# A change to a kernel

A Trainium2 kernel in raw Bass. Each change is traced through the code before it is run; then its result is given, and at the end why.

## The inputs

From the reference program:

~~~python
kernel_name = 'mk_vit_tower_cls_d4_tok_img256_r4_59f81b'
~~~

The reference program's inputs, by name, type and shape:

~~~text
x: float32 [16, 64, 64, 64]
cls_tok: float32 [1, 1, 64]
L0_tok_Wq: float32 [64, 64]
L0_tok_bq: float32 [64]
L0_tok_Wk: float32 [64, 64]
L0_tok_bk: float32 [64]
L0_tok_Wv: float32 [64, 64]
L0_tok_bv: float32 [64]
L0_tok_Wo: float32 [64, 64]
L0_tok_bo: float32 [64]
L0_attn_w_qkv: float32 [1536, 64]
L0_attn_w_out: float32 [64, 512]
L0_attn_b_out: float32 [64]
L0_ffn_sW1: float32 [64, 64]
L0_ffn_sb1: float32 [64]
L0_ffn_sW2: float32 [64, 128]
L0_ffn_sb2: float32 [128]
L0_ffn_sW3: float32 [128, 64]
L0_ffn_sb3: float32 [64]
L0_ffn_eW1: float32 [4, 64, 128]
L0_ffn_eb1: float32 [4, 128]
L0_ffn_eW2: float32 [4, 128, 64]
L0_ffn_eb2: float32 [4, 64]
L0_ffn_eW3: float32 [4, 64, 64]
L0_ffn_eb3: float32 [4, 64]
L0_ffn_gW: float32 [64, 4]
L0_ffn_gb: float32 [4]
L1_attn_Wq: float32 [64, 256]
L1_attn_Wk: float32 [64, 256]
L1_attn_Wv: float32 [64, 256]
L1_attn_Wo: float32 [256, 64]
L1_attn_bo: float32 [64]
L1_ffn_Wq_pk: float32 [64, 512]
L1_ffn_pk_keys: float32 [2, 64, 8, 32]
L1_ffn_Wq: float32 [64, 512]
L1_ffn_keys_table: float32 [32768, 64]
L1_ffn_values_table: float32 [32768, 64]
L1_ffn_Wo: float32 [512, 64]
L2_attn_w_qkv: float32 [192, 64]
L2_attn_w_proj: float32 [64, 64]
L2_attn_b_proj: float32 [64]
L2_attn_rel_bias: float32 [127]
L2_ffn_W_gat: float32 [64, 16]
L2_ffn_att_src: float32 [4, 4]
L2_ffn_att_dst: float32 [4, 4]
L2_ffn_b_gat: float32 [16]
L2_ffn_ln_gamma: float32 [16]
L2_ffn_ln_beta: float32 [16]
L2_ffn_W1: float32 [4, 64, 128]
L2_ffn_b1: float32 [4, 128]
L2_ffn_W2: float32 [4, 128, 64]
L2_ffn_b2: float32 [4, 64]
L2_ffn_edge_index: int32 [2, 262144]
L3_attn_ln_gamma: float32 [64]
L3_attn_ln_beta: float32 [64]
L3_attn_W_qkv: float32 [768, 64]
L3_attn_W_gate: float32 [256, 64]
L3_attn_b_gate: float32 [256]
L3_attn_W_final: float32 [64, 256]
L3_attn_b_final: float32 [64]
L3_ffn_ln1_w: float32 [64]
L3_ffn_ln2_w: float32 [64]
L3_ffn_wq: float32 [64, 64]
L3_ffn_wk: float32 [32, 64]
L3_ffn_wv: float32 [32, 64]
L3_ffn_wo: float32 [64, 64]
L3_ffn_router_w: float32 [8, 64]
L3_ffn_w1: float32 [8, 170, 64]
L3_ffn_w2: float32 [8, 64, 170]
L3_ffn_w3: float32 [8, 170, 64]
~~~

## The kernel

This version passes the check below. Parts that the changes do not touch are left out, as marked.

~~~python
from contextlib import ExitStack, contextmanager
import numpy as np
import concourse.bass as bass
from concourse import mybir
F32 = mybir.dt.float32
BF16 = mybir.dt.bfloat16
U32 = mybir.dt.uint32
I32 = mybir.dt.int32
ALU = mybir.AluOpType
ACT = mybir.ActivationFunctionType
X = mybir.AxisListType.X
B, N, D = 16, 65, 64
T = B * N
IPC = 4
CH = IPC * N
NC = T // CH
NEG = -1.0e30
@contextmanager
def stage(nc, tag, *signals):
    sems = {s: nc.alloc_semaphore(f"{tag}_{s}") for s in signals}
    with ExitStack() as stack:
        def sb(name, shape, dt=F32):
            return stack.enter_context(nc.sbuf_tensor(f"{tag}_{name}", shape, dt))
        def ps(name, shape, dt=F32):
            return stack.enter_context(nc.psum_tensor(f"{tag}_{name}", shape, dt))
        yield sems, sb, ps
    nc.clear_and_free_semaphores(list(sems.values()))
    nc.all_engine_barrier()
def wait_alone(engine, signal, value, passed):
    engine.wait_ge(signal, value)
    engine.sem_inc(passed, 1)
# ... lines 32 to 86 stand in the diff
    nb = heads // per
    nq = wqk.shape[1]
    banks = heads // 4
    PROJ = 5 * N
    img = lambda t, m: t[:, m * N:(m + 1) * N] if isinstance(m, int) else t[:, bass.ds(m * N, N)]
    imgs = lambda t, m: t[:, :, m * N:(m + 1) * N] if isinstance(m, int) else t[:, :, bass.ds(m * N, N)]
    with stage(nc, tag, "x_copied", "kv_copied", "pads", "qk_made", "qk_saved", "v_made", "v_saved", "scores", "masked", "maxed",
# ... lines 94 to 112 left out
        with nc.Block() as block:
# ... lines 114 to 201 left out
            def _(act):
                C = nc.scalar.copy
                def save_qk(m, u):
                    if rope is None:
                        act.wait_ge(s["qk_made"], m + 1)
                        made = psA[u][:, 0:nq * N].rearrange("p (j n) -> p j n", n=N)
                        if not spread_q:
                            C(qx[:, u, :, 0, :], made[:, 0:nb, :])
                        for r in range(per):
                            rows = slice(r * hp, (r + 1) * hp)
                            to = qx[rows, u, :, r, :] if spread_q else kx[rows, u, :, r, 0:N]
                            last = C(to, made[rows, nq - nb:nq, :])
                        last.then_inc(s["qk_saved"], 1)
                def save_v(m, u):
                    act.wait_ge(s["v_made"], m + 1)
                    if spread_q:
                        v_of = vt[:, u, :].rearrange("n (b r two d) -> n b r two d", b=banks, two=2, d=hp)
                        turned = psS[0:N, u, :, :].rearrange("n b (r two c) -> n b r two c", two=2, c=128)
# ... lines 220 to 296 left out
                        V.scalar_tensor_tensor(mine, made, bo, mine, ALU.add, ALU.add).then_inc(s["added"], 1)
                    else:
                        V.tensor_tensor(mine, made, mine, ALU.add).then_inc(s["added"], 1)
# ... lines 300 to 316 left out
def linear_attention(nc, tag, x, h, wq, wkv, wo, bo):
    H, dh, two, nb = 8, 64, 2, 4
    with stage(nc, tag, "wsum", "wmean", "wcentered", "x_copied", "q_made", "kv_made", "q_saved", "squared", "sums",
               "eps", "root", "inverted", "kv_saved", "dots", "dots_saved", "out", "out_saved", "projected", "added") as (s, sb, ps):
        wmean = sb("wmean", [D, 2, 2 * H])
        eps_col = sb("eps", [N, 1])
        xb = sb("xb", [D, two, N])
        q = sb("q", [128, two, nb, N])
        sq = sb("sq", [N, two, 2 * H, dh])
        kv = sb("kv", [N, two, 2 * H, dh])
# ... lines 327 to 332 left out
        steps = B // two
# ... lines 334 to 336 left out
            def _(pool):
                nc.gpsimd.memset(eps_col[:, :], 1e-5).then_inc(s["eps"], 1)
                nc.gpsimd.memset(dots[:, :, :, :], 0.0).then_inc(s["eps"], 1)
                with pool.Fori(0, steps) as i:
                    for u in range(two):
                        nc.gpsimd.tensor_copy(xb[:, u, :], img(x, i, u)).then_inc(s["x_copied"], 1)
                    pool.wait_ge(s["added"], i * two + two)
# ... lines 344 to 412 left out
                        nc.vector.scalar_tensor_tensor(img(h, i, u), psKV[u][0:D, 1, 0:N], bo, img(h, i, u), ALU.add, ALU.add).then_inc(s["added"], 1)
def top2(nc, tag, wT, ident, E, mode, x=None, gw=None, gb=None, scores=None):
    gated = scores is None
    with stage(nc, tag, "logits", "chain", "ones", "tri", "shifted", "exped", "weights", "turned", "saved") as (s, sb, ps):
# ... lines 417 to 428 left out
        with nc.Block() as block:
            @block.gpsimd
            def _(pool):
                nc.gpsimd.memset(tri[:, :, :], 1.0).then_inc(s["ones"], 1)
                pool.wait_ge(s["ones"], 1)
                nc.gpsimd.affine_select(out=tri[:, :, :], in_=tri[:, :, :], compare_op=ALU.is_ge, fill=0.0, base=-1,
                                        pattern=[[1, E], [-1, E]], channel_multiplier=0).then_inc(s["tri"], 1)
            @block.tensor
            def _(pe):
                if gated:
                    for b in range(B):
                        mm = nc.tensor.matmul(logits_ps[:, b, :], x[:, b * N:(b + 1) * N], gw, start=True, stop=True)
                    mm.then_inc(s["logits"], 1)
                pe.wait_ge(s["weights"], 1)
                for b in range(B):
                    mm = nc.tensor.transpose(wT_ps[:, b // IPC, (b % IPC) * N:(b % IPC + 1) * N], z[:, b, :], ident[0:N, 0:N])
                mm.then_inc(s["turned"], 1)
            @block.scalar
            def _(act):
                for n in range(n_exp):
                    act.wait_ge(s["shifted"], n + 1)
                    if mode != "share" and n == n_exp - 1:
                        nc.scalar.activation(z[:, :, :], z[:, :, :], ACT.Exp).then_inc(s["exped"], 1)
                    else:
                        nc.scalar.activation(g[:, :, :], g[:, :, :], ACT.Exp).then_inc(s["exped"], 1)
                act.wait_ge(s["turned"], 1)
                nc.scalar.activation(wT[:, :].rearrange("e (c t) -> e c t", c=NC), wT_ps[:, :, 0:CH], ACT.Copy).then_inc(s["saved"], 1)
            @block.vector
            def _(dve):
                links = [0]
                def link(ins):
                    links[0] += 1
                    ins.then_inc(s["chain"], 1)
                    dve.wait_ge(s["chain"], links[0])
# ... lines 463 to 486 left out
                else:
                    link(V.tensor_reduce(st[:, 0, :], g[:, :, :], X, ALU.max))
                    V.tensor_tensor(z[:, :, :], g[:, :, :], wide(st[:, 0, :]), ALU.subtract).then_inc(s["shifted"], 1)
                    dve.wait_ge(s["exped"], n_exp)
                    link(V.scalar_tensor_tensor(z[:, :, :], rank[:, :, :], 2.0, z[:, :, :], ALU.is_lt, ALU.mult))
# ... lines 492 to 497 stand in the diff
    M = len(W1)
    with stage(nc, tag, "first", "first_saved", "second", "second_saved", "weight", "weighted", "sum", "added") as (s, sb, ps):
        h1 = sb("h1", [128, 2, CH])
        h2 = sb("h2", [128, 2, CH])
        hw = sb("hw", [128, 2, CH])
# ... lines 503 to 510 left out
        with nc.Block() as block:
            @block.tensor
            def _(pe):
                def first(n):
# ... lines 515 to 519 left out
                    nc.tensor.matmul(p1[n % 2][0:n1[m], 0:CH], W1[m], chunk(x, i), start=True, stop=True).then_inc(s["first"], 1)
                def last(n):
# ... lines 522 to 529 left out
                    src = (hw[0:n2[m], gated(i, m) % 2, :] if m else h2[0:n2[m], n % 2, :])
# ... lines 531 to 548 left out
            def _(act):
                for n, (i, m) in enumerate(place):
                    act.wait_ge(s["first"], n + 1)
                    if n >= 2:
                        act.wait_ge(s["second"], n - 1)
                    nc.scalar.activation(h1[0:n1[m], n % 2, :], p1[n % 2][0:n1[m], 0:CH], ACT.Relu, bias=b1[m]).then_inc(s["first_saved"], 1)
                    act.wait_ge(s["second"], n + 1)
                    if n >= 2 and place[n - 2][1]:
                        act.wait_ge(s["weighted"], gated(*place[n - 2]))
                    nc.scalar.activation(h2[0:n2[m], n % 2, :], p2[n % 2][0:n2[m], 0:CH], ACT.Relu, bias=b2[m]).then_inc(s["second_saved"], 1)
            @block.vector
            def _(dve):
                for n, (i, m) in enumerate(place):
                    if m:
                        k = gated(i, m)
                        dve.wait_ge(s["second_saved"], n + 1)
                        dve.wait_ge(s["weight"], k)
                        nc.vector.tensor_tensor(hw[0:n2[m], k % 2, :], h2[0:n2[m], n % 2, :], pw[k % 2][0:n2[m], 0:CH], ALU.mult).then_inc(s["weighted"], 1)
                    if m == M - 1:
                        dve.wait_ge(s["sum"], i + 1)
                        nc.vector.scalar_tensor_tensor(chunk(h, i), acc[:, 0:CH], sb3, chunk(h, i), ALU.add, ALU.add).then_inc(s["added"], 1)
PK = 16
NKEY = 64
TT = 104
# ... lines 573 to 585 stand in the diff
        sim2 = sb("sim2", [TT, G2, NKEY])
        top = sb("top", [TT, G2, PK])
        topi = sb("topi", [TT, G2, PK], U32)
        topf = sb("topf", [TT, G2, PK])
# ... lines 590 to 600 left out
        count = sb("count", [TT, PK])
        own = sb("own", [128, H])
        idxT = sb("idxT", [128, T + TG], U32)
        spread = sb("spread", [128, T, H])
        idx = [sb(f"idx{a}", [128, HG], U32) for a in range(2)]
# ... lines 606 to 622 stand in the diff
                P.affine_select(out=own[:, :], in_=own[:, :], compare_op=ALU.is_ge, fill=0.0, base=0, pattern=[[-PK, H]], channel_multiplier=1).then_inc(s["iota_i"], 1)
                pool.wait_ge(s["iota_i"], 2)
                P.affine_select(out=own[:, :], in_=own[:, :], compare_op=ALU.is_ge, fill=0.0, base=PK - 1, pattern=[[PK, H]], channel_multiplier=-1).then_inc(s["consts"], 1)
                pool.wait_ge(s["consts"], 1)
                with pool.Fori(0, T // TG) as n:
                    for a in range(2):
                        wait_alone(pool, s["staged"], n * 2 + (a + 1), s["passed"])
                        for k in range(HG):
                            P.indirect_dma_start(out=got[a * HG + k][:, :], out_offset=None, in_=table,
                                                 in_offset=bass.IndirectOffsetOnAxis(ap=idx[a][:, k:k + 1], axis=0)).then_inc(s[f"gathered{a}"], 16)
            @block.tensor
            def _(pe):
                M = nc.tensor.matmul
                for j in range(4):
                    for c in range(NC):
                        if j * NC + c >= 4:
                            pe.wait_ge(s["q_saved"], j * NC + c - 3)
                        M(psQ[:, (j * NC + c) % 4, 0:CH], wq[:, j, :], chunk(x, c), start=True, stop=True).then_inc(s["q"], 1)
                pe.wait_ge(s["q_saved"], 4 * NC)
                def score(t):
                    pe.wait_ge(s["q_tile"], t + 1)
                    for f in range(G2):
                        r, j = f % 4, f // 4
                        mm = M(psS[:, r, j * NKEY:(j + 1) * NKEY], qb[32 * r:32 * r + 32, j, :], keys[32 * r:32 * r + 32, j, :], start=True, stop=True)
                    mm.then_inc(s["sim"], 1)
                def turn(t):
# ... lines 649 to 655 stand in the diff
                        for a in range(2):
                            pe.wait_ge(s[f"gathered{a}"], (t * rounds + g) * (16 * HG) + 16 * HG)
                            for k in range(HG):
# ... lines 659 to 672 stand in the diff
                C = lambda out, in_: nc.scalar.activation(out, in_, ACT.Copy)
                for j in range(4):
                    for c in range(NC):
                        n = j * NC + c
                        act.wait_ge(s["q"], n + 1)
                        C(chunk(qT[:, j, :], c), psQ[:, n % 4, 0:CH]).then_inc(s["q_saved"], 1)
                act.wait_ge(s["q_saved"], 4 * NC)
                def score(t):
                    C(qb[:, :, :], qT[:, :, bass.ds(t * TT, TT)]).then_inc(s["q_tile"], 1)
# ... lines 682 to 691 left out
                    wait_alone(act, s["index_saved"], tiles, s["passed"])
# ... lines 693 to 711 left out
            def _(dve):
                V = nc.vector
                dve.wait_ge(s["consts"], 1)
                def score(t):
                    links = [0]
                    def link(ins):
                        links[0] += 1
                        ins.then_inc(s["chain"], 1)
                        wait_alone(dve, s["chain"], t * LINKS + links[0], s["passed"])
# ... lines 721 to 752 left out
                    if not isinstance(t, int) or t:
                        dve.wait_ge(s["turned"], t)
                    link(V.scalar_tensor_tensor(row[:, :, :], half_i[:, 1, :, :], float(NKEY), half_i[:, 0, :, :], ALU.mult, ALU.add))
                    V.tensor_tensor(row[:, :, :], row[:, :, :], head0[:, :, :], ALU.add)
                    V.tensor_tensor(wt[:, :, :], best[:, :, :], best[:, :, 0:1].to_broadcast([TT, H, PK]), ALU.subtract).then_inc(s["shifted"], 1)
                    dve.wait_ge(s["exped"], t + 1)
                    link(V.tensor_reduce(st[:, 0, :], wt[:, :, :], X, ALU.add))
                    link(V.reciprocal(st[:, 1, :], st[:, 0, :]))
                    V.tensor_tensor(wt[:, :, :], wt[:, :, :], st[:, 1, :].unsqueeze(2).to_broadcast([TT, H, PK]), ALU.mult).then_inc(s["rows_ready"], 1)
                    dve.wait_ge(s["index_saved"], t + 1)
                    V.tensor_tensor(spread[:, bass.ds(t * TT, TT), :], psT[:, 1, 0:TT].unsqueeze(2).to_broadcast([128, TT, H]),
                                    own[:, :].unsqueeze(1).to_broadcast([128, TT, H]), ALU.mult).then_inc(s["spread"], 1)
# ... lines 765 to 773 stand in the diff
        with nc.Block() as block:
            @block.tensor
            def _(pe):
                for n in range(2 * NC):
                    if n >= 4:
                        pe.wait_ge(s["saved"], n - 3)
                    nc.tensor.matmul(made[n % 4][:, 0:CH], wg[:, n // NC, :], chunk(x, n % NC), start=True, stop=True).then_inc(s["made"], 1)
            @block.scalar
            def _(act):
                for n in range(2 * NC):
                    act.wait_ge(s["made"], n + 1)
                    nc.scalar.activation(chunk(gate[:, n // NC, :], n % NC), made[n % 4][:, 0:CH], ACT.Sigmoid, bias=bg[:, n // NC:n // NC + 1]).then_inc(s["saved"], 1)
            @block.vector
            def _(dve):
                nc.vector.tensor_tensor(h[:, :], h[:, :], x[:, :], ALU.add).then_inc(s["added"], 1)
# ... lines 789 to 835 left out
            def _(act):
                for n in range(len(place)):
                    act.wait_ge(s["up"], n + 1)
                    if n >= 2:
                        act.wait_ge(s["product"], n - 1)
                    nc.scalar.activation(act_sb[:, n % 2, :, :], p1[n % 2][:, :, 0:CH], ACT.Silu).then_inc(s["silu"], 1)
# ... lines 842 to 862 left out
                        V.tensor_tensor(chunk(h, i), chunk(h, i), acc[:, 0:CH], ALU.add).then_inc(s["added"], 1)
def gelu_experts(nc, tag, x, h, wT, pick, w1, b1, w2, b2, experts, hid):
    place = [(i, e) for i in range(NC) for e in range(experts)]
    with stage(nc, tag, "weight", "up", "gelu", "weighted", "sum", "added") as (s, sb, ps):
# ... lines 867 to 871 left out
        with nc.Block() as block:
# ... lines 873 to 894 left out
            def _(act):
                for n, (i, e) in enumerate(place):
                    act.wait_ge(s["up"], n + 1)
                    if n >= 2:
                        act.wait_ge(s["weighted"], n - 1)
                    nc.scalar.activation(act_sb[:, n % 2, :], p1[n % 2][:, 0:CH], ACT.Gelu, bias=b1[:, e:e + 1]).then_inc(s["gelu"], 1)
            @block.vector
            def _(dve):
                for n, (i, e) in enumerate(place):
                    dve.wait_ge(s["gelu"], n + 1)
                    dve.wait_ge(s["weight"], n + 1)
                    nc.vector.tensor_tensor(hw[:, n % 2, :], act_sb[:, n % 2, :], pw[n % 2][:, 0:CH], ALU.mult).then_inc(s["weighted"], 1)
# ... lines 907 to 978 stand in the diff
                        if t >= 2:
                            pe.wait_ge(s["added"], r * NT + (t - 1))
                        for c in range(NC):
                            for k in range(ROUND):
                                mm = M(psC[0:TT, t % 2, c, 0:CH], hot[:, 0, k, t * TT:(t + 1) * TT], hot[:, 1, k, c * CH:(c + 1) * CH],
                                       start=(k == 0), stop=(k == ROUND - 1))
                        mm.then_inc(s["counted"], 1)
                    pe.wait_ge(s["added"], r * NT + NT)
                with pe.Fori(0, ROUNDS) as r:
                    round_(r)
                pe.wait_ge(s["flag_int"], 1)
# ... lines 990 to 993 left out
                for t in range(NT):
                    pe.wait_ge(s["loops"], NT)
                    if t >= 2:
                        pe.wait_ge(s["made"], t - 1)
                    for o in range(NT):
                        mm = nc.tensor.transpose(psC[0:TT, t % 2, o // 4, (o % 4) * TT:(o % 4 + 1) * TT], countT[:, o, t * TT:(t + 1) * TT], ident[0:TT, 0:TT])
                    mm.then_inc(s["turned"], 1)
            @block.vector
            def _(dve):
                links = [0]
                def link(ins):
# ... lines 1005 to 1038 stand in the diff
                    wait_alone(dve, s["rchain"], r * RLINKS + n, s["passed"])
                def round_(r):
                    rlink(r, 1, V.max(top[:, :], key[:, :]))
                    V.match_replace(key[:, :], top[:, :], key[:, :], 0.0)
                    rlink(r, 2, V.tensor_copy(top_u[:, 0, :], top[:, :]))
# ... lines 1044 to 1047 left out
                    for k in range(ROUND):
                        V.tensor_scalar(hot[:, 0, k, :], place[:, :], top_f[:, 0, k:k + 1], None, ALU.is_equal)
                        last = V.tensor_scalar(hot[:, 1, k, :], place[:, :], top_f[:, 1, k:k + 1], None, ALU.is_equal)
                    last.then_inc(s["round_hot"], 1)
                    for t in range(NT):
                        dve.wait_ge(s["counted"], r * NT + (t + 1))
# ... lines 1054 to 1060 stand in the diff
                V.tensor_scalar(flag[:, :], flag[:, :], 1.0, None, ALU.min).then_inc(s["flag"], 1)
                dve.wait_ge(s["flag_int"], 1)
                left = dve.value_load(flag_i[0:1, 0:1], min_val=0, max_val=1)
# ... lines 1064 to 1071 stand in the diff
                    dve.wait_ge(s["turned"], t + 1)
                    for lo, hi in ((0, 8), (8, NT)):
                        last = V.tensor_scalar(absent[:, t, lo * TT:hi * TT].rearrange("p (c n) -> p c n", n=min(4, hi - lo) * TT),
                                               psC[0:TT, t % 2, lo // 4:(hi + 3) // 4, 0:min(4, hi - lo) * TT], 0.5, NEG, ALU.is_lt, ALU.mult)
                    last.then_inc(s["made"], 1)
            @block.scalar
            def _(act):
                act.wait_ge(s["flag"], 2)
                nc.scalar.activation(flag_i[:, :], flag[:, :], ACT.Copy).then_inc(s["flag_int"], 1)
def graph_scores(nc, tag, x, wgat, att, att_col, rows, ident, pick, countT, absent, scores):
    K, E = 4, 4
    W = 32
    two = 2
    with stage(nc, tag, "zeros", "ones", "sel", "made", "saved", "chain", "spread", "maxed", "parts", "turned", "turned_saved",
# ... lines 1086 to 1091 left out
        zero = sb("zero", [TT, CH])
# ... lines 1093 to 1095 left out
        M = sb("m", [TT, NT, K])
# ... lines 1097 to 1104 left out
        sq = sb("sq", [N, B, K * E])
        st = sb("st", [N, 4, B])
        den = sb("den", [N, B, K])
        eps_col = sb("eps", [N, 1])
        psA = ps("banks", [128, 2, NC, 512])
        by_chunk = lambda t: t.rearrange("p (c n) -> p c n", c=NC)
        V = nc.vector
        with nc.Block() as block:
# ... lines 1113 to 1215 left out
            def _(dve):
                links = [0]
                def link(ins):
                    links[0] += 1
                    ins.then_inc(s["chain"], 1)
                    dve.wait_ge(s["chain"], links[0])
# ... lines 1222 to 1224 left out
                made = psA[0:TT, 1, 0, 0:NT * K * E].rearrange("p (t k e) -> p t k e", k=K, e=E)
# ... lines 1226 to 1287 left out
def pool_tokens(nc, tag, x_dram, h, wq, wk, wv, wo, cols, cls, ident):
    H, L, G, R, PAIRS = 8, 64, 64, 4, B // 2
    IH = 2 * H
    with stage(nc, tag, "loaded_even", "loaded_odd", "ones", "masks", "summed", "sums", "regrouped", "meaned", "q_made", "q_saved", "spread", "qk_made", "qk_saved",
# ... lines 1292 to 1308 left out
        psC = ps("c", [128, 2, 512])
        psA = ps("ka", [128, 2, 512])
        psS = ps("s", [128, 2, 512])
        psT = [ps(f"t{p}", [128, 512]) for p in range(2)]
        V = nc.vector
# ... lines 1314 to 1326 left out
        with nc.Block() as block:
            @block.sync
            def _(sp):
                for n in range(PAIRS):
                    if n >= 2:
                        sp.wait_ge(s["regrouped"], (n - 1) * 8)
                    sp.dma_start(x[:, n % 2, :], x_dram[2 * n:2 * n + 2].rearrange("i d w h -> (i d) (w h)")).then_inc(s["loaded_odd" if n % 2 else "loaded_even"], 16)
# ... lines 1334 to 1417 left out
            def _(act):
# ... lines 1419 to 1431 left out
                def back(n, u):
                    act.wait_ge(s["p_turned"], n + 1)
                    for p in range(2):
                        half = slice(p * L, (p + 1) * L)
# ... lines 1436 to 1442 left out
            def _(dve):
                def mean(n, u):
# ... lines 1445 to 1471 left out
                def back(n, u):
# ... lines 1473 to 1479 left out
                    for i in range(2):
                        made = psC[i * 64:(i + 1) * 64, :, :].rearrange("d c (g i h) -> d i h (c g)", i=2, h=H)[:, i, :, :]
# ... lines 1482 to 1513 left out
                    P.tensor_scalar(alibi[:, head, :], alibi[:, head, :], 0.5 ** (head + 1) * 32.0 ** 0.5, None, ALU.mult).then_inc(s["chain"], 1)
# ... lines 1515 to 1523 left out
            def _(pool):
                nc.gpsimd.memset(window[:, :], NEG).then_inc(s["filled"], 1)
                pool.wait_ge(s["loaded"], 32)
                nc.gpsimd.tensor_scalar(window[:, :], window[:, :], 8.0 ** 0.5, None, ALU.mult).then_inc(s["scaled"], 1)
            @block.sync
            def _(sp):
                sp.wait_ge(s["filled"], 1)
                sp.dma_start(window[0:WS, 0:WS], toeplitz).then_inc(s["loaded"], 16)
                sp.dma_start(window[WS:N, WS:2 * WS], last).then_inc(s["loaded"], 16)
# ... lines 1533 to 1536 left out
            def _(sp):
                for to, source in pairs[0::2]:
                    sp.dma_start(to, source).then_inc(s["loaded"], 16)
                sp.wait_ge(s["loaded"], 16 * len(pairs))
            @block.scalar
            def _(act):
                for to, source in pairs[1::2]:
                    act.dma_start(to, source).then_inc(s["loaded"], 16)
def store(nc, h, out):
    with stage(nc, "store", "stored") as (s, sb, ps):
        with nc.Block() as block:
            @block.sync
            def _(sp):
                sp.dma_start(out, h[:, :]).then_inc(s["stored"], 16)
                sp.wait_ge(s["stored"], 16)
def weights(nc, stack, dram, *names):
    to = {n: stack.enter_context(nc.sbuf_tensor(f"w_{n}", list(dram[n].shape), F32)) for n in names}
    load(nc, "load_" + names[0], [(to[n][tuple(slice(None) for _ in dram[n].shape)], dram[n]) for n in names])
    return to
def tower(nc, dram, out):
    E = 4
    with stage(nc, "tower") as (_, sb, _ps), ExitStack() as stack:
        h, x = sb("h", [D, T]), sb("x", [D, T])
        ones, ident = sb("ones", [D, D]), sb("ident", [128, 128])
# ... lines 1561 to 1566 stand in the diff
            window_bias(nc, window, dram["a2_toeplitz"], dram["a2_last"])
            with ExitStack() as own:
                w = weights(nc, own, dram, "tok_wq", "tok_wk", "tok_wv", "tok_wo", "tok_cols", "cls")
                pool_tokens(nc, "tok", dram["x"], h, w["tok_wq"][:, :], w["tok_wk"][:, :], w["tok_wv"], w["tok_wo"], w["tok_cols"], w["cls"][:, 0:1], ident)
            w = weights(nc, early, dram, "a0_wq", "a0_wkv", "a0_wo", "a0_bo", "f0_gw", "f0_gb", "f0_sW1", "f0_sW2", "f0_sW3", "f0_sb",
# ... lines 1572 to 1581 left out
            layer_norm(nc, "a1_ln", h, x, ones)
            attention(nc, "a1", x, h, w["a1_wqk"], w["a1_wv"][:, :], w["a1_wo"], ident, heads=8, hp=32, scale=32.0 ** -0.5,
                      bias=alibi[:, :, :].rearrange("n (b r) c -> n b r c", r=4), bo=w["a1_bo"][:, 0:1])
        with ExitStack() as own:
# ... lines 1586 to 1592 stand in the diff
            w = weights(nc, own, dram, "a2_wqk", "a2_wv", "a2_wo", "a2_bo", "f2_wgat", "f2_att", "f2_att_col", "f2_rows", "f2_w1", "f2_b1", "f2_w2", "f2_b2")
            layer_norm(nc, "a2_ln", h, x, ones)
            attention(nc, "a2", x, h, w["a2_wqk"], w["a2_wv"][:, :], w["a2_wo"], ident, heads=8, hp=32, scale=8.0 ** -0.5, keys=128,
                      bo=w["a2_bo"][:, 0:1], bias=window[:, :].unsqueeze(1).unsqueeze(1).to_broadcast([N, 2, 4, 128]))
            layer_norm(nc, "f2_ln", h, x, ones)
            scores = own.enter_context(nc.sbuf_tensor("f2_scores", [N, B, E], F32))
# ... lines 1599 to 1605 stand in the diff
        with ExitStack() as own:
            w = weights(nc, own, dram, "a3_wqk", "a3_wv", "a3_wo", "a3_wg", "a3_bg", "a3_cols", "f3_wqk", "f3_wv", "f3_wo", "f3_rope", "f3_cols",
                        "f3_router", "f3_w1", "f3_w3", "f3_w2")
            xn = own.enter_context(nc.sbuf_tensor("xn", [D, T], F32))
# ... lines 1610 to 1617 left out
            attention(nc, "f3_att", xn, x, w["f3_wqk"], w["f3_wv"][:, :], w["f3_wo"], ident, heads=4, hp=32, scale=16.0 ** -0.5, rope=w["f3_rope"],
                      bias=causal[:, :].unsqueeze(1).unsqueeze(1).to_broadcast([N, 1, 4, N]))
# ... lines 1620 to 1633 left out
def lay_out(inputs):
# ... lines 1635 to 1646 left out
    sb = np.zeros((128, 3), np.float32)
# ... lines 1648 to 1655 left out
    keys, values = t("keys_table").reshape(8, 4096, D), t("values_table").reshape(8, 4096, D)
    table = np.empty((8, 4096, 2 * D), np.float32)
    table[0::2, :, :D], table[0::2, :, D:] = keys[0::2], values[0::2]
    table[1::2, :, :D], table[1::2, :, D:] = values[1::2], keys[1::2]
    out.update(f1_wqpk=t("Wq_pk").reshape(D, 4, 128), f1_keys=t("pk_keys").transpose(0, 2, 3, 1).reshape(4, 128, 64).transpose(1, 0, 2),
               f1_table=table.reshape(-1, 2 * D), f1_wq=t("Wq").reshape(D, 4, 128), f1_wo=t("Wo").reshape(4, 128, D).transpose(1, 0, 2))
    t = lambda n: g["L2_attn_" + n]
    w = t("w_qkv").T
    first, second = range(0, 4), range(4, 8)
# ... lines 1665 to 1671 left out
    out.update(f2_wgat=t("W_gat"), f2_att=np.broadcast_to(np.stack([t("att_src").reshape(16), t("att_dst").reshape(16)]), (TT, 2, 16)),
               f2_att_col=t("att_src").reshape(16, 1), f2_rows=np.broadcast_to(np.stack([t("b_gat"), t("ln_gamma"), t("ln_beta")]), (N, 3, 16)),
               f2_w1=t("W1").transpose(1, 0, 2), f2_b1=t("b1").T, f2_w2=t("W2").transpose(1, 0, 2), f2_b2=t("b2"),
               f2_src=t("edge_index")[0], f2_dst=t("edge_index")[1])
# ... lines 1676 to 1695 left out
def kernel(**inputs):
# ... lines 1697 to 1700 left out
    dram = {n[3:]: nc.dram_tensor(n, a.shape, mybir.dt.from_np(a.dtype), kind="ExternalInput").ap() for n, a in arrays.items()}
# ... lines 1702 to 1705 left out
~~~

## The check

Each version is built for the chip and then run in the instruction-level simulator with its race detector on. The run must end, and the outputs must be finite and agree with the reference within bounds. A version can fail by a data race, a semaphore race, a deadlock, NaN or inf, wrong values, a read of memory that it has not written, or a refusal by the build. The simulator fills memory that was never written with NaN and refuses most reads of bytes that still belong to an earlier tile.

## Change 1, to the kernel above

~~~diff
--- before.py
+++ after.py
@@ -32,55 +32,58 @@
 def layer_norm(nc, tag, src, dst, ones, eps=1e-5, center=True, gain=None, shift=None):
     with stage(nc, tag, "mean", "centered", "squared", "var", "std", "rstd", "normed", "gained", "eps") as (s, sb, ps):
         mean_ps = ps("mean", [D, NC, 512]) if center else None
-        var_ps = ps("var", [D, NC, 512])
+        var_ps = ps("var", [2 * D, 2, 512])
         cent = sb("cent", [D, T])
         sq = sb("sq", [D, T])
-        rstd = sb("rstd", [D, T])
-        std = sb("std", [D, T])
-        eps_col = sb("eps", [D, 1])
+        rstd = sb("rstd", [2 * D, 2, CH])
+        std = sb("std", [2 * D, 2, CH])
+        eps_col = sb("eps", [2 * D, 1])
+        unused = sb("unused", [2 * D, 1])
         tok = lambda t, c: t[:, c * CH:(c + 1) * CH]
+        half = lambda c: slice(c // 2 * D, (c // 2 + 1) * D)
         base = cent if center else src
+        in_turn = (0, 2, 1, 3)
         with nc.Block() as block:
             @block.tensor
             def _(pe):
                 if center:
-                    for c in range(NC):
+                    for c in in_turn:
                         nc.tensor.matmul(mean_ps[:, c, 0:CH], ones[:, :], tok(src, c), start=True, stop=True).then_inc(s["mean"], 1)
-                for c in range(NC):
-                    pe.wait_ge(s["squared"], c + 1)
-                    nc.tensor.matmul(var_ps[:, c, 0:CH], ones[:, :], tok(sq, c), start=True, stop=True).then_inc(s["var"], 1)
+                for n, c in enumerate(in_turn):
+                    pe.wait_ge(s["squared"], n + 1)
+                    nc.tensor.matmul(var_ps[half(c), c % 2, 0:CH], ones[:, :], tok(sq, c), start=True, stop=True).then_inc(s["var"], 1)
             @block.gpsimd
             def _(pool):
                 nc.gpsimd.memset(eps_col[:, :], eps).then_inc(s["eps"], 1)
             @block.scalar
             def _(act):
                 act.wait_ge(s["eps"], 1)
-                for c in range(NC):
-                    if center:
-                        act.wait_ge(s["centered"], c + 1)
-                    nc.scalar.activation(tok(sq, c), tok(base, c), ACT.Square).then_inc(s["squared"], 1)
-                for c in range(NC):
-                    act.wait_ge(s["var"], c + 1)
-                    nc.scalar.activation(tok(std, c), var_ps[:, c, 0:CH], ACT.Sqrt, bias=eps_col[:, 0:1]).then_inc(s["std"], 1)
+                nc.scalar.activation(unused[:, :], eps_col[:, :], ACT.Sqrt)
+                for b in range(2):
+                    act.wait_ge(s["var"], 2 * b + 2)
+                    nc.scalar.activation(std[:, b, :], var_ps[:, b, 0:CH], ACT.Sqrt, bias=eps_col[:, 0:1]).then_inc(s["std"], 1)
             @block.vector
             def _(dve):
-                if center:
-                    for c in range(NC):
-                        dve.wait_ge(s["mean"], c + 1)
-                        nc.vector.tensor_tensor(tok(cent, c), tok(src, c), mean_ps[:, c, 0:CH], ALU.subtract).then_inc(s["centered"], 1)
-                for c in range(NC):
-                    dve.wait_ge(s["std"], c + 1)
-                    nc.vector.reciprocal(tok(rstd, c), tok(std, c)).then_inc(s["rstd"], 1)
-                for c in range(NC):
-                    dve.wait_ge(s["rstd"], c + 1)
-                    nc.vector.tensor_tensor(tok(dst, c), tok(base, c), tok(rstd, c), ALU.mult).then_inc(s["normed"], 1)
+                V = nc.vector
+                for n, c in enumerate(in_turn):
+                    if center:
+                        dve.wait_ge(s["mean"], n + 1)
+                        V.tensor_tensor(tok(cent, c), tok(src, c), mean_ps[:, c, 0:CH], ALU.subtract).then_inc(s["centered"], 1)
+                        dve.wait_ge(s["centered"], n + 1)
+                    V.tensor_tensor(tok(sq, c), tok(base, c), tok(base, c), ALU.mult).then_inc(s["squared"], 1)
+                for b in range(2):
+                    dve.wait_ge(s["std"], b + 1)
+                    V.reciprocal(rstd[:, b, :], std[:, b, :]).then_inc(s["rstd"], 1)
+                for n, c in enumerate(in_turn):
+                    dve.wait_ge(s["rstd"], n // 2 + 1)
+                    V.tensor_tensor(tok(dst, c), tok(base, c), rstd[half(c), c % 2, :], ALU.mult).then_inc(s["normed"], 1)
                 if gain is not None:
-                    for c in range(NC):
-                        dve.wait_ge(s["normed"], c + 1)
+                    for n, c in enumerate(in_turn):
+                        dve.wait_ge(s["normed"], n + 1)
                         if shift is not None:
-                            nc.vector.tensor_scalar(tok(dst, c), tok(dst, c), gain, shift, ALU.mult, ALU.add).then_inc(s["gained"], 1)
+                            V.tensor_scalar(tok(dst, c), tok(dst, c), gain, shift, ALU.mult, ALU.add).then_inc(s["gained"], 1)
                         else:
-                            nc.vector.tensor_scalar(tok(dst, c), tok(dst, c), gain, None, ALU.mult).then_inc(s["gained"], 1)
+                            V.tensor_scalar(tok(dst, c), tok(dst, c), gain, None, ALU.mult).then_inc(s["gained"], 1)
 def attention(nc, tag, x, h, wqk, wv, wo, ident, *, heads, hp, scale, bias=None, bo=None, keys=N,
               kv=None, rope=None, gate=None, over_queries=False):
     per = 128 // hp
@@ -492,6 +495,10 @@
                     link(V.tensor_reduce(st[:, 0, :], z[:, :, :], X, ALU.add))
                 link(V.reciprocal(st[:, 1, :], st[:, 0, :]))
                 V.tensor_tensor(z[:, :, :], z[:, :, :], wide(st[:, 1, :]), ALU.mult).then_inc(s["weights"], 1)
+KEY = 2048
+LOW = 32
+HIGH = T // LOW + 1
+LC = 46
 def chunk(t, i):
     return t[:, i * CH:(i + 1) * CH]
 def relu_experts(nc, tag, x, h, wT, pick, W1, b1, W2, b2, W3, sb3, eb3):
@@ -573,13 +580,26 @@
 NT = T // TT
 TG = 8
 HG = TG // 2
-def product_keys(nc, tag, x, wq, keys, table, kv, ident):
+def product_keys(nc, tag, x, wq, keys, table, kv, ident, src_ap, dst_ap, key, hist):
     H, G2, SL = 8, 16, slice(None)
     LINKS = 21
     rounds = TT // TG
     early = 8
+    late = rounds - early
+    L = key.shape[1]
+    LP = (NT - 1) * late * LC
+    assert LP >= L
     with stage(nc, tag, "q", "q_saved", "iota_i", "consts", "q_tile", "sim", "sim_saved", "chain", "shifted", "exped", "rows_ready",
-               "turned", "index_saved", "spread", "staged", "gathered0", "gathered1", "weighed", "kv_saved", "passed") as (s, sb, ps):
+               "turned", "index_saved", "spread", "staged", "gathered0", "gathered1", "weighed", "kv_saved", "passed",
+               "edges_loaded", "digit_chain", "zero", "hot", "hot_used", "hist", "hist_saved") as (s, sb, ps):
+        src = sb("src", [128, L], I32)
+        dst = sb("dst", [128, L], I32)
+        srcf = sb("srcf", [128, L])
+        digits = sb("digits", [128, 2, LP], BF16)
+        hot_hi = sb("hot_hi", [128, LC, HIGH], BF16)
+        hot_lo = sb("hot_lo", [128, LC, LOW], BF16)
+        digit = sb("digit", [128, HIGH], BF16)
+        zero = sb("zero", [128, HIGH], BF16)
         qT = sb("qT", [128, 4, T])
         qb = sb("qb", [128, 4, TT])
         sim = sb("sim", [TT, G2, NKEY])
@@ -606,17 +626,24 @@
         got = [sb(f"got{n}", [128, 128]) for n in range(TG)]
         psQ = ps("s", [128, 4, 512])
         psS = psQ[0:TT, :, :]
-        psT = ps("t", [128, 2, 512])
+        psT = ps("t", [128, 2, 256])
+        psH = ps("h", [128, 512])[0:HIGH, 0:LOW]
         psG = [ps(f"g{a}", [128, 512]) for a in range(2)]
         full = [TT, H, PK, PK]
         with nc.Block() as block:
             def gather_at(t, g):
                 return t * TT + g * TG
+            @block.sync
+            def _(sp):
+                sp.dma_start(src[:, :], src_ap.rearrange("(p l) -> p l", p=128)).then_inc(s["edges_loaded"], 16)
+                sp.dma_start(dst[:, :], dst_ap.rearrange("(p l) -> p l", p=128)).then_inc(s["edges_loaded"], 16)
             @block.gpsimd
             def _(pool):
                 P = nc.gpsimd
                 P.iota(head0[:, :, :], [[NKEY * NKEY, H], [0, PK]], base=0, channel_multiplier=0, allow_small_or_imprecise_dtypes=True)
                 P.iota(count[:, :], [[1, PK]], base=0, channel_multiplier=0, allow_small_or_imprecise_dtypes=True)
+                P.iota(digit[:, :], [[1, HIGH]], base=0, channel_multiplier=0, allow_small_or_imprecise_dtypes=True)
+                P.memset(zero[:, :], 0.0).then_inc(s["zero"], 1)
                 P.memset(own[:, :], 1.0).then_inc(s["iota_i"], 1)
                 pool.wait_ge(s["iota_i"], 1)
                 P.memset(idxT[:, T:T + TG], 0)
@@ -649,7 +676,7 @@
                     pe.wait_ge(s["rows_ready"], t + 1)
                     nc.tensor.transpose(psT[:, 0, 0:TT], row[:, :, :].rearrange("n h k -> n (h k)"), ident[0:TT, 0:TT])
                     nc.tensor.transpose(psT[:, 1, 0:TT], wt[:, :, :].rearrange("n h k -> n (h k)"), ident[0:TT, 0:TT]).then_inc(s["turned"], 1)
-                def weigh(t, first, steps):
+                def weigh(t, first, steps, count_edges=False):
                     wait_alone(pe, s["spread"], t + 1, s["passed"])
                     with pe.Fori(0, steps) as k_:
                         g = k_ + first
@@ -659,14 +686,23 @@
                                 mm = M(psG[a][:, k * H:(k + 1) * H], got[a * HG + k][:, :],
                                        spread[:, bass.ds(gather_at(t, g) + (a * HG + k), 1), :].rearrange("p o h -> p (o h)"), start=True, stop=True)
                             mm.then_inc(s["weighed"], 1)
+                        if count_edges:
+                            pe.wait_ge(s["hot"], t * late + k_ + 1)
+                            for k in range(LC):
+                                mm = M(psH, hot_hi[:, k, :], hot_lo[:, k, :], start=False, stop=False, skip_group_check=True)
+                            mm.then_inc(s["hot_used"], 1)
                         pe.wait_ge(s["kv_saved"], (t * rounds + g) * 2 + 2)
+                pe.wait_ge(s["zero"], 1)
+                M(psH, zero[:, :], zero[:, 0:LOW], start=True, stop=False)
+                pe.sem_inc(s["hot_used"], 1)
                 score(0)
                 turn(0)
                 with pe.Fori(0, NT - 1) as t:
                     score(t + 1)
                     weigh(t, 0, early)
                     turn(t + 1)
-                    weigh(t, early, rounds - early)
+                    weigh(t, early, late, count_edges=True)
+                M(psH, zero[:, :], zero[:, 0:LOW], start=False, stop=True).then_inc(s["hist"], 1)
                 weigh(NT - 1, 0, rounds)
             @block.scalar
             def _(act):
@@ -765,9 +801,40 @@
                     assert links[0] <= LINKS, links
                     while links[0] < LINKS:
                         link(V.tensor_copy(st[:, 0, 0:1], st[:, 1, 0:1]))
+                def digits_and_keys():
+                    links = [0]
+                    def link(ins):
+                        links[0] += 1
+                        ins.then_inc(s["digit_chain"], 1)
+                        dve.wait_ge(s["digit_chain"], links[0])
+                    hi, lo = digits[:, 0, 0:L], digits[:, 1, 0:L]
+                    V.memset(digits[:, :, L:], 2.0 * LOW)
+                    dve.wait_ge(s["edges_loaded"], 32)
+                    link(V.tensor_copy(srcf[:, :], src[:, :]))
+                    link(V.tensor_copy(key[:, :], dst[:, :]))
+                    link(V.tensor_scalar(src[:, :], dst[:, :], 5, None, ALU.logical_shift_right))
+                    link(V.tensor_copy(hi, src[:, :]))
+                    link(V.tensor_scalar(src[:, :], dst[:, :], LOW - 1, None, ALU.bitwise_and))
+                    link(V.tensor_copy(lo, src[:, :]))
+                    true = src[:, :].bitcast(F32)
+                    link(V.tensor_scalar(true, srcf[:, :], float(T - 1), None, ALU.is_lt))
+                    link(V.scalar_tensor_tensor(lo, true, 2.0 * LOW, lo, ALU.mult, ALU.add))
+                    link(V.scalar_tensor_tensor(true, key[:, :], float(T), true, ALU.is_lt, ALU.mult))
+                    link(V.scalar_tensor_tensor(key[:, :], key[:, :], float(KEY), srcf[:, :], ALU.mult, ALU.add))
+                    link(V.scalar_tensor_tensor(key[:, :], key[:, :], 1.0, true, ALU.add, ALU.mult))
                 score(0)
+                digits_and_keys()
                 with dve.Fori(0, NT - 1) as t:
                     score(t + 1)
+                    with dve.Fori(0, late) as k:
+                        wait_alone(dve, s["hot_used"], t * late + k + 1, s["passed"])
+                        cols = lambda d: digits[:, d, bass.ds((t * late + k) * LC, LC)]
+                        for d, (to, n) in enumerate(((hot_hi, HIGH), (hot_lo, LOW))):
+                            last = V.tensor_tensor(to[:, :, :], cols(d).unsqueeze(2).to_broadcast([128, LC, n]),
+                                                   digit[:, 0:n].unsqueeze(1).to_broadcast([128, LC, n]), ALU.is_equal)
+                        last.then_inc(s["hot"], 1)
+                dve.wait_ge(s["hist"], 1)
+                V.tensor_copy(hist[:, :], psH).then_inc(s["hist_saved"], 1)
 def gate_values(nc, tag, x, h, wg, bg, gate):
     with stage(nc, tag, "made", "saved", "added") as (s, sb, ps):
         made = [ps(f"g{k}", [128, 512]) for k in range(4)]
@@ -907,72 +974,39 @@
                     if e == experts - 1:
                         dve.wait_ge(s["sum"], i + 1)
                         nc.vector.tensor_tensor(chunk(h, i), chunk(h, i), acc[:, 0:CH], ALU.add).then_inc(s["added"], 1)
-M_ALL = 16 * 1024
 ROUND = 8
 ROUNDS = 3
-def edge_counts(nc, tag, src_ap, dst_ap, ident, countT, absent):
-    E = src_ap.shape[0]
-    L = E // 128
-    LOW = 32
-    HIGH = T // LOW + 1
-    CK = 32
-    steps = L // (2 * CK)
-    KEY = 2048
-    with stage(nc, tag, "loaded", "chain", "iota", "hot", "hot_used", "zeros", "hist", "hist_saved", "hist_out", "hist_in", "rchain",
-               "round_hot", "counted", "added", "flag", "flag_int", "rounds_done", "loops", "turned", "made", "passed") as (s, sb, ps):
-        src = sb("src", [128, L], I32)
-        dst = sb("dst", [128, L], I32)
-        key = sb("key", [128, L])
-        srcf = sb("srcf", [128, L])
-        dig = sb("dig", [128, 2, L], BF16)
-        count = sb("count", [128, HIGH + 1], BF16)
-        hot_hi = sb("hot_hi", [128, 2, CK, HIGH], BF16)
-        hot_lo = sb("hot_lo", [128, 2, CK, LOW], BF16)
+def edge_counts(nc, tag, key, hist, ident, countT, absent):
+    L = key.shape[1]
+    with stage(nc, tag, "chain", "iota", "zeros", "hist_out", "hist_in", "rchain",
+               "round_hot", "counted", "added", "flag", "flag_int", "loops", "turned", "made", "passed") as (s, sb, ps):
         place = sb("place", [128, T])
-        zero = sb("zero", [128, T], BF16)
         hot = sb("hot", [128, 2, ROUND, T], BF16)
         top = sb("top", [128, ROUND])
         top_u = sb("top_u", [128, 3, ROUND], U32)
         top_f = sb("top_f", [128, 2, ROUND])
         flag = sb("flag", [128, 1])
         flag_i = sb("flag_i", [128, 1], I32)
-        hist = sb("hist", [HIGH, LOW])
         hist_dram = nc.dram_tensor(f"{tag}_hist_dram", (HIGH * LOW,), F32).ap()
         psC = ps("c", [128, 2, 4, 512])
-        psH = psC[0:HIGH, 0, 0, 0:LOW]
         V = nc.vector
         with nc.Block() as block:
             @block.sync
             def _(sp):
-                sp.dma_start(src[:, :], src_ap.rearrange("(p l) -> p l", p=128)).then_inc(s["loaded"], 16)
-                sp.dma_start(dst[:, :], dst_ap.rearrange("(p l) -> p l", p=128)).then_inc(s["loaded"], 16)
-                sp.wait_ge(s["hist_saved"], 1)
                 sp.dma_start(hist_dram.rearrange("(a b) -> a b", b=LOW), hist[:, :]).then_inc(s["hist_out"], 16)
                 sp.wait_ge(s["hist_out"], 16)
-                sp.wait_ge(s["rounds_done"], 1)
+                sp.wait_ge(s["zeros"], 1)
                 sp.dma_start(countT[TT - 1:TT, NT - 1, :], hist_dram[0:T].rearrange("(a n) -> a n", a=1)).then_inc(s["hist_in"], 16)
             @block.gpsimd
             def _(pool):
                 P = nc.gpsimd
-                P.iota(count[:, :], [[1, HIGH + 1]], base=0, channel_multiplier=0, allow_small_or_imprecise_dtypes=True)
                 P.iota(place[:, :], [[1, T]], base=0, channel_multiplier=0, allow_small_or_imprecise_dtypes=True).then_inc(s["iota"], 1)
-                P.memset(zero[:, :], 0.0).then_inc(s["zeros"], 1)
                 P.memset(countT[:, :, :], 0.0).then_inc(s["zeros"], 1)
                 pool.wait_ge(s["flag"], 1)
                 P.partition_all_reduce(flag[:, :], flag[:, :], 128, bass.bass_isa.ReduceOp.max).then_inc(s["flag"], 1)
             @block.tensor
             def _(pe):
                 M = nc.tensor.matmul
-                pe.wait_ge(s["zeros"], 1)
-                M(psH, zero[:, 0:HIGH], zero[:, 0:LOW], start=True, stop=False)
-                with pe.Fori(0, steps) as i:
-                    for a in range(2):
-                        pe.wait_ge(s["hot"], i * 2 + (a + 1))
-                        for k in range(CK):
-                            mm = M(psH, hot_hi[:, a, k, :], hot_lo[:, a, k, :], start=False, stop=False, skip_group_check=True)
-                        mm.then_inc(s["hot_used"], 1)
-                M(psH, zero[:, 0:HIGH], zero[:, 0:LOW], start=False, stop=True).then_inc(s["hist"], 1)
-                pe.wait_ge(s["hist_saved"], 1)
                 def round_(r):
                     pe.wait_ge(s["round_hot"], r + 1)
                     for t in range(NT):
@@ -1005,34 +1039,7 @@
                     links[0] += 1
                     ins.then_inc(s["chain"], 1)
                     dve.wait_ge(s["chain"], links[0])
-                dve.wait_ge(s["loaded"], 32)
                 dve.wait_ge(s["iota"], 1)
-                link(V.tensor_copy(srcf[:, :], src[:, :]))
-                link(V.tensor_copy(key[:, :], dst[:, :]))
-                link(V.tensor_scalar(src[:, :], dst[:, :], 5, None, ALU.logical_shift_right))
-                link(V.tensor_copy(dig[:, 0, :], src[:, :]))
-                link(V.tensor_scalar(src[:, :], dst[:, :], LOW - 1, None, ALU.bitwise_and))
-                link(V.tensor_copy(dig[:, 1, :], src[:, :]))
-                true = src[:, :].bitcast(F32)
-                link(V.tensor_scalar(true, srcf[:, :], float(T - 1), None, ALU.is_lt))
-                link(V.scalar_tensor_tensor(dig[:, 1, :], true, 2.0 * LOW, dig[:, 1, :], ALU.mult, ALU.add))
-                link(V.scalar_tensor_tensor(true, key[:, :], float(T), true, ALU.is_lt, ALU.mult))
-                link(V.scalar_tensor_tensor(key[:, :], key[:, :], float(KEY), srcf[:, :], ALU.mult, ALU.add))
-                link(V.scalar_tensor_tensor(key[:, :], key[:, :], 1.0, true, ALU.add, ALU.mult))
-                def hist_half(i, a):
-                    cols = lambda d: dig[:, d, bass.ds(i * (2 * CK) + a * CK, CK)]
-                    for d, (to, n) in enumerate(((hot_hi, HIGH), (hot_lo, LOW))):
-                        last = V.tensor_tensor(to[:, a, :, :], cols(d).unsqueeze(2).to_broadcast([128, CK, n]),
-                                               count[:, 0:n].unsqueeze(1).to_broadcast([128, CK, n]), ALU.is_equal)
-                    last.then_inc(s["hot"], 1)
-                hist_half(0, 0)
-                hist_half(0, 1)
-                with dve.Fori(0, steps - 1) as i:
-                    for a in range(2):
-                        dve.wait_ge(s["hot_used"], i * 2 + (a + 1))
-                        hist_half(i + 1, a)
-                dve.wait_ge(s["hist"], 1)
-                V.tensor_copy(hist[:, :], psH).then_inc(s["hist_saved"], 1)
                 RLINKS = 6
                 def rlink(r, n, ins):
                     ins.then_inc(s["rchain"], 1)
@@ -1054,7 +1061,8 @@
                         V.tensor_tensor(countT[:, t, :].rearrange("p (c n) -> p c n", c=NC), countT[:, t, :].rearrange("p (c n) -> p c n", c=NC),
                                         psC[0:TT, t % 2, :, 0:CH], ALU.add).then_inc(s["added"], 1)
                     rlink(r, 6, V.tensor_copy(top_u[:, 0, 0:1], top_u[:, 1, 0:1]))
-                dve.wait_ge(s["zeros"], 2)
+                dve.wait_ge(s["zeros"], 1)
+                dve.wait_ge(s["hist_in"], 16)
                 with dve.Fori(0, ROUNDS) as r:
                     round_(r)
                 link(V.tensor_reduce(flag[:, :], key[:, :], X, ALU.max))
@@ -1064,8 +1072,6 @@
                 with dve.If(left > 0):
                     with dve.Fori(ROUNDS, L // ROUND) as r:
                         round_(r)
-                V.tensor_copy(top[:, 0:1], flag[:, :]).then_inc(s["rounds_done"], 1)
-                dve.wait_ge(s["hist_in"], 16)
                 for t in range(NT):
                     V.tensor_tensor(countT[:, t, t * TT:(t + 1) * TT], countT[:, t, t * TT:(t + 1) * TT], ident[0:TT, 0:TT], ALU.add).then_inc(s["loops"], 1)
                 for t in range(NT):
@@ -1561,6 +1567,7 @@
         pick = sb("pick", [8, 8, 128])
         causal, window = sb("causal", [N, N]), sb("window", [N, 2 * 64])
         wT = sb("wt", [8, T])
+        key, hist = sb("key", [128, dram["f2_src"].shape[0] // 128]), sb("hist", [HIGH, LOW])
         with ExitStack() as early:
             alibi = early.enter_context(nc.sbuf_tensor("alibi", [N, 8, N], F32))
             constants(nc, ones, ident, pick, causal, alibi)
@@ -1586,7 +1593,7 @@
             w = weights(nc, own, dram, "f1_wqpk", "f1_keys", "f1_wq", "f1_wo")
             layer_norm(nc, "f1_ln", h, x, ones)
             kv = own.enter_context(nc.sbuf_tensor("f1_kv", [128, 8, T], F32))
-            product_keys(nc, "f1_keys", x, w["f1_wqpk"], w["f1_keys"], dram["f1_table"], kv, ident)
+            product_keys(nc, "f1_keys", x, w["f1_wqpk"], w["f1_keys"], dram["f1_table"], kv, ident, dram["f2_src"], dram["f2_dst"], key, hist)
             attention(nc, "f1", x, h, w["f1_wq"], None, w["f1_wo"], ident, heads=8, hp=64, scale=64.0 ** -0.5, kv=kv,
                       bias=causal[:, :].unsqueeze(1).unsqueeze(1).to_broadcast([N, 2, 4, N]))
         with ExitStack() as own:
@@ -1599,7 +1606,7 @@
             with ExitStack() as graph:
                 countT = graph.enter_context(nc.sbuf_tensor("f2_count", [TT, NT, T], F32))
                 absent = graph.enter_context(nc.sbuf_tensor("f2_absent", [TT, NT, T], F32))
-                edge_counts(nc, "f2_edges", dram["f2_src"], dram["f2_dst"], ident, countT, absent)
+                edge_counts(nc, "f2_edges", key, hist, ident, countT, absent)
                 graph_scores(nc, "f2_gat", x, w["f2_wgat"][:, :], w["f2_att"], w["f2_att_col"][:, 0:1], w["f2_rows"], ident, pick, countT, absent, scores)
             top2(nc, "f2_top", wT[0:E], ident, E, "softmax", scores=scores)
             gelu_experts(nc, "f2", x, h, wT[0:E], pick[0:E], w["f2_w1"], w["f2_b1"], w["f2_w2"], w["f2_b2"][:, :], E, 2 * D)
~~~

### Trace

1. Hunks in order.
- `layer_norm`: `var_ps` becomes [128, 2, 512] (2 banks), `rstd` and `std` [128, 2, CH], `eps_col` [128, 1], new `unused`; order `in_turn`; squares move from Scalar to Vector; the final multiply reads `rstd[half(c), c % 2, :]`.
- New constants `KEY`, `LOW`, `HIGH`, `LC`.
- `product_keys` signature and buffers: `src`, `dst`, `srcf`, `digits`, `hot_hi`, `hot_lo`, `digit`, `zero`, and seven semaphores.
- `psT` shrinks to [128, 2, 256], `psH` is added; two DMAs; iota `digit`, memset `zero`.
- PE: zero matmul, `count_edges` in `weigh`, closing matmul, `hist`.
- Vector: `digits_and_keys`, loop of `late` hot builds, copy to `hist`.
- `edge_counts`: histogram part removed; `hist_in` is now awaited before the rounds.
- `tower`: `key` and `hist` allocated and passed.

2. Layer-norm numbers: T = 1040, CH = 260, NC = 4, D = 64. `half(c)` is `slice(c // 2 * D, (c // 2 + 1) * D)`: c=0 and c=1 give 0:64, c=2 and c=3 give 64:128. The order 0, 2, 1, 3 puts var matmuls at (0:64, bank 0), (64:128, bank 0), (0:64, bank 1), (64:128, bank 1). Does the second `start=True` in bank 0 harm the first? The Trainium skill (PSUM page) limits the clear to the written quadrants, and nothing accumulates. Each output takes 260 fp32, under 512. Scalar waits `var` >= 2 for b=0 and 4 for b=1, exactly when each bank is full. No collision: PE has left bank 0 by then.

3. Layer-norm waits. `mean` counts 1..4 in `in_turn` order, matching Vector's `n + 1`. `centered` is awaited before the square reads `cent`. `squared` n+1 releases PE. `std` b+1 precedes the reciprocal; `rstd` is awaited at 1, 1, 2, 2, matching banks c % 2 = 0, 0, 1, 1. The data order closes. `unused` has no reader, and its Sqrt input `eps_col` is covered by `wait_ge(s["eps"], 1)`.

4. Operand legality of the layer-norm multiplies. For n=0, c=0: `tok(base, 0)` starts at partition 0 and `rstd[0:64, 0, :]` at 0. For n=1, c=2: `V.tensor_tensor(tok(dst, c), tok(base, c), rstd[half(c), c % 2, :], ALU.mult)`. `base` is `cent`, sb [D, T], starting at partition 0, or `src`, a [D, T] tensor sliced from 0. `rstd` is `sb("rstd", [2 * D, 2, CH])`, in SBUF, sliced 64:128, so it starts at partition 64. Both tensor inputs are in SBUF with start partitions 0 and 64. Is that allowed? The Trainium skill's VectorE page says that the compiler back end compares the start partitions of the SBUF inputs of `tensor_tensor` and refuses the instruction with NCC_IBIR297 when they differ. The mismatch repeats at c=3, in every call of `layer_norm`. In the old text `rstd` was [D, T] and both inputs started at 0. The printed lines offer no escape: neither operand is in PSUM.

5. The other two-input Vector ops here: the mean subtraction has its second input in PSUM; the square reads `tok(base, c)` twice, same partitions. `V.reciprocal` has one input. Only the c=2 and c=3 multiplies are affected.

6. `product_keys` sizes: TT=104, NT=10, rounds=13, early=8, late=5. LP = 9 * 5 * 46 = 2070. L is key's width, edges / 128; the assert needs L <= 2070. The input list prints `L2_ffn_edge_index` as [2, 262144], so L is 262144 / 128 = 2048 and the assert holds. With L 2048, the memset covers 22 columns with 64.0, matching no digit 0..31, so padding adds nothing. The last slice starts at 44 * 46 = 2024 and ends at 2070, in bounds. The `digit` iota covers 0..32, exact in BF16; low digits with the 64 offset reach 95, also exact.

7. PSUM banks: `psQ` 4, `psT` 2 * 256 * 4 = 2048 bytes, 1 bank, `psH` 1, `psG` 2: 8 in all. Do the two halves of `psT`, now in one bank, collide? Scalar reads half 0 before `index_saved`; Vector waits `index_saved` t+1 before reading half 1. PE's next transposes follow `rows_ready`, signalled later on Vector. `weigh` also waits `spread`. Two transposes with cleared bits never accumulate on each other, so no harm. Scalar's exact reading lines are left out.

8. Hot handshake. PE waits `zero` 1, runs the zero matmul, then `pe.sem_inc(s["hot_used"], 1)` gives 1. Vector at t=0, k=0 waits 1, builds, `hot`=1; PE waits 0+0+1=1, runs 46 matmuls, `hot_used`=2. Vector k=1 waits 2. Middle t=4, k=2: Vector waits 23, PE waits `hot` 23 and makes `hot_used` 24. Last t=8, k=4: 45 and 45. The early `sem_inc` can precede the zero matmul's completion, but that matmul reads `zero`, not the hot buffers. `last.then_inc` follows the hot_hi op on the same queue, and Vector is strict FIFO. Vector reads `digit` after `wait_ge(s["consts"], 1)`; Pool wrote it before the two-stage `own` chain, on the same queue. The digit iota has no increment of its own; `zero`'s later memset has. Does that leave a possible unordered pair? Each Q7 core serves its own partitions in sequence, so the later `consts` completion, which needs all cores, covers it.

9. Deadlock check. Vector's `score(t+1)` needs `turn(t+1)`, which PE issues after `weigh(t, 0, early)`, needing only `spread` t+1 from the previous score, gathers and `kv_saved`. Then both sides meet in the late loops. No cycle appears.

10. Histogram group: opening `start=True` in `psH`'s own bank, 45 * 46 accumulates, a closing zero matmul with `hist`, then Vector waits 1 and copies. `hist` [33, 32] matches `psH`. The stage's end barrier orders it before `edge_counts`.

11. `digits_and_keys`: `edges_loaded` >= 32 is both DMAs in full. Each step is linked, so `src` reuse as `true` is ordered. The memset of the tail is followed by linked ops on the same engine.

12. `edge_counts`: sync waits `hist_out` 16 and `zeros` 1, writes row TT-1 of tile NT-1; Vector waits `zeros` 1 and `hist_in` 16. The row was formerly written after the rounds and is now added to by them. Valid keys need src below T-1, so real edges add 0 there. How a zero key decodes stands in left-out lines, so this stays a small unknown.

13. Space: the added tensors (`src`, `dst`, `srcf`, `key`, `digits`, hot buffers) can reach about 47 KB per partition if L is 2048; other buffers are left out, so the total cannot be formed.

14. Weighing. The semaphore and PSUM changes hold on the printed lines. The certain fault is the `tensor_tensor` with SBUF inputs starting at partitions 0 and 64, present on every schedule and met at build, ahead of any possible value fault in the histogram row. The forecast is a refusal by the build; the doubt is whether this build applies that rule.

Verdict before the run: the build refuses it (chance of passing: 27 in 100).

### Result

The version passed the check.

## Why change 1 passed

A near version was refused by the build:

~~~text
AssertionError: tensor_tensor on nc.gpsimd: divide with in0 dt.float32, in1 dt.float32 and out dt.float32 has no Pool-engine datapath: with a floating-point out the Pool engine runs only pow, or add, subtract and mult on floating-point inputs (neuron-cc: NCC_IBIR766 "the Pool engine only supports pow/add/subtract/mult for float TensorTensor", or NCC_IXCG966 / NCC_IXCG083 when in0 is a 32- or 64-bit integer); use nc.vector.tensor_tensor
  line 1703, in kernel: tower(nc, dram, out)
  line 1573, in tower: layer_norm(nc, "a0_ln", h, x, ones)
  line 52, in layer_norm: @block.gpsimd
[cut]
~~~

From that version to this one:

~~~diff
--- before.py
+++ after.py
@@ -31,51 +31,58 @@
     engine.sem_inc(passed, 1)
 def layer_norm(nc, tag, src, dst, ones, eps=1e-5, center=True, gain=None, shift=None):
-    with stage(nc, tag, "mean", "centered", "squared", "var", "std", "normed", "gained", "eps") as (s, sb, ps):
+    with stage(nc, tag, "mean", "centered", "squared", "var", "std", "rstd", "normed", "gained", "eps") as (s, sb, ps):
         mean_ps = ps("mean", [D, NC, 512]) if center else None
-        var_ps = ps("var", [D, NC, 512])
+        var_ps = ps("var", [2 * D, 2, 512])
         cent = sb("cent", [D, T])
         sq = sb("sq", [D, T])
-        std = sb("std", [D, T])
-        eps_col = sb("eps", [D, 1])
-        unused = sb("unused", [D, 1])
+        rstd = sb("rstd", [2 * D, 2, CH])
+        std = sb("std", [2 * D, 2, CH])
+        eps_col = sb("eps", [2 * D, 1])
+        unused = sb("unused", [2 * D, 1])
         tok = lambda t, c: t[:, c * CH:(c + 1) * CH]
+        half = lambda c: slice(c // 2 * D, (c // 2 + 1) * D)
         base = cent if center else src
+        in_turn = (0, 2, 1, 3)
         with nc.Block() as block:
             @block.tensor
             def _(pe):
                 if center:
-                    for c in range(NC):
+                    for c in in_turn:
                         nc.tensor.matmul(mean_ps[:, c, 0:CH], ones[:, :], tok(src, c), start=True, stop=True).then_inc(s["mean"], 1)
-                for c in range(NC):
-                    pe.wait_ge(s["squared"], c + 1)
-                    nc.tensor.matmul(var_ps[:, c, 0:CH], ones[:, :], tok(sq, c), start=True, stop=True).then_inc(s["var"], 1)
+                for n, c in enumerate(in_turn):
+                    pe.wait_ge(s["squared"], n + 1)
+                    nc.tensor.matmul(var_ps[half(c), c % 2, 0:CH], ones[:, :], tok(sq, c), start=True, stop=True).then_inc(s["var"], 1)
             @block.gpsimd
             def _(pool):
                 nc.gpsimd.memset(eps_col[:, :], eps).then_inc(s["eps"], 1)
-                for c in range(NC):
-                    pool.wait_ge(s["std"], c + 1)
-                    nc.gpsimd.tensor_tensor(tok(dst, c), tok(base, c), tok(std, c), ALU.divide).then_inc(s["normed"], 1)
             @block.scalar
             def _(act):
                 act.wait_ge(s["eps"], 1)
                 nc.scalar.activation(unused[:, :], eps_col[:, :], ACT.Sqrt)
-                for c in range(NC):
-                    act.wait_ge(s["var"], c + 1)
-                    nc.scalar.activation(tok(std, c), var_ps[:, c, 0:CH], ACT.Sqrt, bias=eps_col[:, 0:1]).then_inc(s["std"], 1)
+                for b in range(2):
+                    act.wait_ge(s["var"], 2 * b + 2)
+                    nc.scalar.activation(std[:, b, :], var_ps[:, b, 0:CH], ACT.Sqrt, bias=eps_col[:, 0:1]).then_inc(s["std"], 1)
             @block.vector
             def _(dve):
-                for c in range(NC):
+                V = nc.vector
+                for n, c in enumerate(in_turn):
                     if center:
-                        dve.wait_ge(s["mean"], c + 1)
-                        nc.vector.tensor_tensor(tok(cent, c), tok(src, c), mean_ps[:, c, 0:CH], ALU.subtract).then_inc(s["centered"], 1)
-                        dve.wait_ge(s["centered"], c + 1)
-                    nc.vector.tensor_tensor(tok(sq, c), tok(base, c), tok(base, c), ALU.mult).then_inc(s["squared"], 1)
+                        dve.wait_ge(s["mean"], n + 1)
+                        V.tensor_tensor(tok(cent, c), tok(src, c), mean_ps[:, c, 0:CH], ALU.subtract).then_inc(s["centered"], 1)
+                        dve.wait_ge(s["centered"], n + 1)
+                    V.tensor_tensor(tok(sq, c), tok(base, c), tok(base, c), ALU.mult).then_inc(s["squared"], 1)
+                for b in range(2):
+                    dve.wait_ge(s["std"], b + 1)
+                    V.reciprocal(rstd[:, b, :], std[:, b, :]).then_inc(s["rstd"], 1)
+                for n, c in enumerate(in_turn):
+                    dve.wait_ge(s["rstd"], n // 2 + 1)
+                    V.tensor_tensor(tok(dst, c), tok(base, c), rstd[half(c), c % 2, :], ALU.mult).then_inc(s["normed"], 1)
                 if gain is not None:
-                    for c in range(NC):
-                        dve.wait_ge(s["normed"], c + 1)
+                    for n, c in enumerate(in_turn):
+                        dve.wait_ge(s["normed"], n + 1)
                         if shift is not None:
-                            nc.vector.tensor_scalar(tok(dst, c), tok(dst, c), gain, shift, ALU.mult, ALU.add).then_inc(s["gained"], 1)
+                            V.tensor_scalar(tok(dst, c), tok(dst, c), gain, shift, ALU.mult, ALU.add).then_inc(s["gained"], 1)
                         else:
-                            nc.vector.tensor_scalar(tok(dst, c), tok(dst, c), gain, None, ALU.mult).then_inc(s["gained"], 1)
+                            V.tensor_scalar(tok(dst, c), tok(dst, c), gain, None, ALU.mult).then_inc(s["gained"], 1)
 def attention(nc, tag, x, h, wqk, wv, wo, ident, *, heads, hp, scale, bias=None, bo=None, keys=N,
               kv=None, rope=None, gate=None, over_queries=False):
~~~

The near version is refused at `nc.gpsimd.tensor_tensor(tok(dst, c), tok(base, c), tok(std, c), ALU.divide)`. Its message gives the rule: with a floating-point out, Pool runs only pow, or add, subtract and mult. This version leaves Pool only `nc.gpsimd.memset(eps_col[:, :], eps)`. Vector does `V.reciprocal(rstd[:, b, :], std[:, b, :])`, waits `dve.wait_ge(s["rstd"], n // 2 + 1)`, then multiplies.

The riskiest new access is `rstd[half(c), c % 2, :]` beside `tok(base, c)`: SBUF starts 64 and 0 for c = 2 and 3. The VectorE page says the back end refuses such a `tensor_tensor` with NCC_IBIR297. The build accepted it, so page and result disagree, and no message explains why.

By that page's hang model (not run on a chip), the next multiply, c = 1, reads `rstd` on partitions 0 to 63, not 64 to 127. The c = 3 multiply does share those quadrants, but its input at 64 differs from the last first-input quadrant, so it is held and not exposed.

The values hold because half and bank select the same chunk on both sides: `var_ps[half(c), c % 2, 0:CH]`, with Scalar waiting `2 * b + 2`.

The trace in hindsight. Step 4 went wrong: "The printed lines offer no escape". It took the page's NCC_IBIR297 sentence as a certain refusal in this build; the result contradicts it. What the printed code did support was testing the same page's hang model: c = 2, then c = 1 on the other half, then a held c = 3. The step never did this. Nothing printed before the run shows whether this build applies the rule, so a doubt was fair but "certain" in step 14 was not.

No step asked which operations Pool still carries in `layer_norm`, the point of the near refusal; the printed block holds only a memset.

Recounted: the handshake of step 8 (45 and 45 at t = 8, k = 4), LP = 2070, eight PSUM banks and about 47 KB if L is 2048 all stand. Step 12's small unknown did not become a fault in the run.

To carry over. When a layout change packs halves at partitions 0 and 64, trace the two-SBUF-input Vector operations through the hang model as well as the quoted refusal, and treat the refusal as a risk, not a certainty. When arithmetic moves between engines, check each operation against that engine's list: Pool has no floating-point divide in `tensor_tensor`.
